# A change to a kernel

A Trainium2 kernel in raw Bass. Each change is traced through the code before it is run; then its result is given, and at the end why.

## The inputs

From the reference program:

~~~python
kernel_name = 'mk_xattn_seq_d2_seqx_r2_97a2a7'
~~~

The reference program's inputs, by name, type and shape:

~~~text
x: float32 [8, 512, 640]
ctx_2048: float32 [8, 77, 1024]
fside_S_0: float32 [512]
L0_xattn_Wq: float32 [640, 640]
L0_xattn_Wk: float32 [640, 1024]
L0_xattn_Wv: float32 [640, 1024]
L0_xattn_Wk_ip: float32 [640, 1024]
L0_xattn_Wv_ip: float32 [640, 1024]
L0_xattn_Wo: float32 [640, 640]
L0_xattn_bo: float32 [640]
L1_xattn_W_q: float32 [640, 640]
L1_xattn_W_k: float32 [1024, 640]
L1_xattn_W_v: float32 [1024, 640]
L1_xattn_W_k_ip: float32 [1024, 640]
L1_xattn_W_v_ip: float32 [1024, 640]
L1_xattn_W_out: float32 [640, 640]
L1_xattn_b_out: float32 [640]
~~~

## The kernel

This version passes the check below. Parts that the changes do not touch are left out, as marked.

~~~python
from contextlib import ExitStack
import concourse.bass as bass
from concourse import mybir
F32 = mybir.dt.float32
F32R = mybir.dt.float32r
I32 = mybir.dt.int32
ALU = mybir.AluOpType
ACT = mybir.ActivationFunctionType
AX = mybir.AxisListType
B, S, C, E_CTX, L = 8, 512, 640, 1024, 77
H = 20
D = C // H
P = 128
N_IP = 4
L_TEXT = L - N_IP
KC = C // P
KE = E_CTX // P
NT = S // P
HG = P // D
G = H // HG
GL = HG * L
SCALE = float(D) ** -0.5
SEM_SCALE = 0.5
EPS = 1e-12
WIN = 96
WIN_IP = WIN + HG * N_IP
E_PAD = WIN - L + 1
E_ROW = NT * GL + E_PAD
TOK = B * L
SLOTS = 10
RSQRT_MAGIC = 0x5F3759DF - (1 << 22)
NEWTON_STEPS = 3
PASSES = ((0, 0), (0, 1), (1, 0))
def program(nc, xT, ctxT, mask, L0_WqT, L0_WkT, L0_WvT, L0_WoT, L0_bo, L1_Wq, L1_Wk, L1_Wv, L1_Wkip, L1_Wvip,
            L1_Wo, L1_bo, outT):
    x1T = nc.dram_tensor("x1T", (B, C, S), F32, kind="Internal").ap()
    keys = [nc.dram_tensor(f"keys{i}", (B, P, 2, G, L), F32, kind="Internal").ap() for i in range(2)]
    values = [nc.dram_tensor(f"values{i}", (TOK, C), F32, kind="Internal").ap() for i in range(2)]
    values_ip = nc.dram_tensor("values_ip", (B * N_IP, C), F32, kind="Internal").ap()
    gram = nc.dram_tensor("gram", (B, L, L), F32, kind="Internal").ap()
    split_weights = [nc.dram_tensor(f"split_weights{i}", (P, 2, KC, C), F32, kind="Internal").ap() for i in range(2)]
    with ExitStack() as ctx:
        sb = lambda name, shape, dt: ctx.enter_context(nc.sbuf_tensor(name, shape, dt))
        wq_hl = sb("wq_hl", [P, 2, KC, C], F32R)
        wo_hl = sb("wo_hl", [P, 2, KC, C], F32R)
        with ExitStack() as early:
            craw = early.enter_context(nc.sbuf_tensor("craw", [P, KE, TOK], F32))
# ... lines 48 to 53 left out
def context_block(nc, ctxT, weights, later_weights, x0, keys, values, values_ip, gram, split_weights, wq_hl, wo_hl, x_hl, craw):
    K0, V0, KIP, VIP, K1, V1 = range(6)
    TB = -(-TOK // P)
    NB_H = B // 2
    HALF = NB_H * L
    NIP = B * N_IP
    KM = (G + 1) // 2
    VC = C // 2
    BANKS = 6
    K_RING = 3
    k_chunks = lambda j: [(j, 0, KM * P), (j, KM * P, C - KM * P)]
    v_chunks = lambda j: [(j, 0, VC), (j, VC, VC)]
    (k0a, k0b), (k1a, k1b) = k_chunks(K0), k_chunks(K1)
    (v0a, v0b), (v1a, v1b), (kipa, kipb), (vipa, vipb) = (v_chunks(j) for j in (V0, V1, KIP, VIP))
    chunks = [k0a, k0b, v0a, kipa, v0b, kipb, vipa, k1a, vipb, k1b, v1a, v1b]
    WQ1, WO1, X0, WQ0, WO0 = "wq1", "wo1", "x0", "wq0", "wo0"
    beside = {k1a: [WQ1], k1b: [WO1], v1a: [X0, WQ0], v1b: [WO0]}
    loads = [chunks[0]]
    for i, chunk in enumerate(chunks):
        loads += chunks[i + 1:i + 2] + beside.get(chunk, [])
    k_parts = lambda load: ((0, KE // 2), (KE // 2, KE)) if load in chunks else ((0, KC // 2 + 1), (KC // 2 + 1, KC))
    ctx_parts = [(0, 0, KE // 2), (0, KE // 2, KE), (1, 0, KE)]
    with ExitStack() as ctx:
        sb = lambda name, shape, dt=F32: ctx.enter_context(nc.sbuf_tensor(name, shape, dt))
        ps = lambda name, shape: ctx.enter_context(nc.psum_tensor(name, shape, F32))
        sem = lambda name: ctx.enter_context(nc.semaphore(name))
# ... lines 80 to 111 left out
        w1_out = [sem(f"w1_out{i}") for i in range(2)]
        def units_of(chunk):
            j, c0, n = chunk
            if j in (K0, K1):
                return [(j, m, h) for h in range(2) for m in range(c0 // P, (c0 + n) // P)]
            return [(j, t, c0) for t in range(1 if j in (KIP, VIP) else TB)]
        units = [u for chunk in chunks for u in units_of(chunk)]
        index = {u: i for i, u in enumerate(units)}
# ... lines 120 to 126 left out
        def read_out(u):
            if u in kindex:
                return k_lo, kindex[u] + 1
            if u[0] == KIP:
                return kip_cp[kip_engine(u)], 1
            return v_cp[vindex[u] % 2], vindex[u] // 2 + 1
        def raw_view(load, q):
            if load in chunks:
                return raw[q % 2][:, 0:KE * load[2]].rearrange("p (k c) -> p k c", k=KE)
            n = S if load == X0 else C
            return raw[q % 2][:, 0:KC * n].rearrange("p (k c) -> p k c", k=KC)
        def split_target(load):
            if load in chunks:
                return whl[chunks.index(load) % 2][:, :, :, 0:load[2]]
            return {WQ1: wq_hl, WO1: wo_hl, X0: x_hl, WQ0: wq_hl, WO0: wo_hl}[load][:]
# ... lines 142 to 144 left out
            def load(q, what, ks=None):
                if what in chunks:
                    j, c0, n = what
                    src = weights[j][:, c0:c0 + n]
                else:
                    src = x0 if what == X0 else later_weights[what]
                dst, src = raw_view(what, q), src.rearrange("(k p) c -> p k c", p=P)
                return pool.dma_start(dst, src) if ks is None else pool.dma_start(dst[:, ks[0]:ks[1]], src[:, ks[0]:ks[1]])
            def load_ctx(i):
                h, k0, k1 = ctx_parts[i]
                pool.dma_start(craw[:, k0:k1, h * HALF:(h + 1) * HALF],
                               ctxT.rearrange("(k p) t -> p k t", p=P)[:, k0:k1, h * HALF:(h + 1) * HALF]).then_inc(ctx_in[i], 16)
# ... lines 157 to 175 left out
        def _(sp):
            def store_k(u):
                i = kindex[u]
                j, m, h = u
                sp.wait_ge(k_lo, i + 1)
                sp.wait_ge(k_hi, i + 1)
                for hl in range(2):
                    sp.dma_start(keys[0 if j == K0 else 1][h * NB_H:(h + 1) * NB_H, :, hl, m, :].rearrange("b p l -> p b l"),
                                 kst[i % K_RING][:, hl, :].bitcast(F32).rearrange("p (b l) -> p b l", l=L)).then_inc(k_out[i % K_RING], 16)
            def store_v(u):
                e, i = vindex[u] % 2, vindex[u] // 2
                j, t, c0 = u
                n = rows_of(j, t)
                sp.wait_ge(v_cp[e], i + 1)
                dst = values_ip if j == VIP else values[0 if j == V0 else 1][t * P:t * P + n, :]
                sp.dma_start(dst[:, c0:c0 + VC], vst[e][i % 2][0:n, :]).then_inc(v_out[e][i % 2], 16)
            for chunk in chunks:
# ... lines 193 to 201 left out
                for i, what in enumerate((WQ1, WO1)):
                    if what in beside.get(chunk, []):
                        sp.wait_ge(w_hi, 2 * loads.index(what) + 2)
                        sp.wait_ge(w_lo, 2 * loads.index(what) + 2)
                        sp.dma_start(split_weights[i], (wq_hl, wo_hl)[i][:].bitcast(F32)).then_inc(w1_out[i], 16)
            for r in range(K_RING):
# ... lines 208 to 215 left out
        def _(act):
            def split_ctx(i):
                h, k0, k1 = ctx_parts[i]
                at = slice(h * HALF, (h + 1) * HALF)
                act.wait_ge(ctx_in[i], 16)
                nc.scalar.activation(chl[:, 0, k0:k1, at], craw[:, k0:k1, at], ACT.Copy).then_inc(c_hi, 1)
            def split(q, part):
                what = loads[q]
                if q == 0:
                    act.wait_ge(first_in[part], 16)
                elif part == 0:
                    act.wait_ge(raw_in[q % 2], 16 * (q // 2 + q % 2))
                if part == 0 and what in chunks and chunks.index(what) >= 2:
                    act.wait_ge(u_ps, jobs_end[chunks[chunks.index(what) - 2]])
                if part == 0 and what == X0:
                    act.wait_ge(g_ps, B)
                    act.wait_ge(c_lo, len(ctx_parts))
                    act.wait_ge(sq_done, 3)
                if part == 0 and what in (WQ0, WO0):
                    act.wait_ge(w1_out[(WQ0, WO0).index(what)], 16)
                k0, k1 = k_parts(what)[part]
                nc.scalar.activation(split_target(what)[:, 0, k0:k1], raw_view(what, q)[:, k0:k1], ACT.Copy).then_inc(w_hi, 1)
            def evac(u):
                act.wait_ge(u_ps, index[u] + 1)
                bank = ups[index[u] % BANKS]
                j = u[0]
                if u in kindex:
                    i = kindex[u]
                    if i >= K_RING:
                        act.wait_ge(k_out[i % K_RING], 32 * (i // K_RING))
                    n = L if j == K0 else L_TEXT
                    nc.scalar.activation(kst[i % K_RING][:, 0, :].rearrange("p (b l) -> p b l", l=L)[:, :, 0:n],
                                         bank[:, 0:HALF].rearrange("p (b l) -> p b l", l=L)[:, :, 0:n],
                                         ACT.Copy).then_inc(k_hi, 1)
                elif j == KIP:
                    nc.scalar.activation(kip[:, u[2]:u[2] + VC], bank[0:NIP, 0:VC], ACT.Copy).then_inc(kip_cp[0], 1)
                else:
                    i, n = vindex[u] // 2, rows_of(j, u[1])
                    if i >= 2:
                        act.wait_ge(v_out[0][i % 2], 16 * (i // 2))
                    nc.scalar.activation(vst[0][i % 2][0:n, :], bank[0:n, 0:VC], ACT.Copy).then_inc(v_cp[0], 1)
            for i in range(2):
                split(0, i)
                split_ctx(i)
            split_ctx(2)
            for i, chunk in enumerate(chunks):
                for what in chunks[i + 1:i + 2] + beside.get(chunk, []):
                    for part in range(2):
                        split(loads.index(what), part)
                for u in units_of(chunk):
                    if u in kindex or u[0] == KIP and kip_engine(u) == 0 or u in vindex and vindex[u] % 2 == 0:
                        evac(u)
                if chunk == v0b:
                    for b in range(B):
                        act.wait_ge(g_ps, b + 1)
                        nc.scalar.activation(gst[:, b, 0:L_TEXT], mps[b % 2][0:L, 0:L_TEXT], ACT.Copy).then_inc(g_cp, 1)
                if chunk == kipb:
                    act.wait_ge(kipT_ps, 1)
                    nc.scalar.activation(kipT[:, 0], mps[1][:, 0:G * NIP].rearrange("p (g t) -> p g t", t=NIP),
                                         ACT.Copy).then_inc(kipT_hi, 1)
        @block.vector
        def _(dve):
            def split_ctx(i):
                h, k0, k1 = ctx_parts[i]
                at = slice(h * HALF, (h + 1) * HALF)
                dve.wait_ge(c_hi, i + 1)
                nc.vector.tensor_tensor(chl[:, 1, k0:k1, at], craw[:, k0:k1, at], chl[:, 0, k0:k1, at].bitcast(F32),
                                        ALU.subtract).then_inc(c_lo, 1)
            def split(q, part):
                what = loads[q]
                dve.wait_ge(w_hi, 2 * q + part + 1)
                k0, k1 = k_parts(what)[part]
                w = split_target(what)
                nc.vector.tensor_tensor(w[:, 1, k0:k1], raw_view(what, q)[:, k0:k1], w[:, 0, k0:k1].bitcast(F32),
                                        ALU.subtract).then_inc(w_lo, 1)
            def evac(u):
                bank = ups[index[u] % BANKS]
                j = u[0]
                if u in kindex:
                    i = kindex[u]
                    _, m, h = u
                    n = L if j == K0 else L_TEXT
                    dve.wait_ge(k_hi, i + 1)
                    view = lambda a: a.rearrange("p (b l) -> p b l", l=L)
                    kv = [view(kst[i % K_RING][:, hl, :]) for hl in range(2)]
                    if j == K1:
                        dve.wait_ge(kipT_lo, 1)
                        for hl in range(2):
                            nc.vector.tensor_copy(
                                kv[hl][:, :, L_TEXT:L],
                                kipT[:, hl, m, h * NB_H * N_IP:(h + 1) * NB_H * N_IP].bitcast(F32).rearrange("p (b n) -> p b n", n=N_IP))
                    nc.vector.tensor_tensor(kv[1][:, :, 0:n], view(bank[:, 0:HALF])[:, :, 0:n],
                                            kv[0][:, :, 0:n].bitcast(F32), ALU.subtract).then_inc(k_lo, 1)
                    return
                dve.wait_ge(u_ps, index[u] + 1)
                if j == KIP:
                    nc.vector.tensor_copy(kip[:, u[2]:u[2] + VC], bank[0:NIP, 0:VC]).then_inc(kip_cp[1], 1)
                else:
                    i, n = vindex[u] // 2, rows_of(j, u[1])
                    if i >= 2:
                        dve.wait_ge(v_out[1][i % 2], 16 * (i // 2))
                    nc.vector.tensor_copy(vst[1][i % 2][0:n, :], bank[0:n, 0:VC]).then_inc(v_cp[1], 1)
            for i in range(2):
                split(0, i)
                split_ctx(i)
            split_ctx(2)
            for i, chunk in enumerate(chunks):
                for what in chunks[i + 1:i + 2] + beside.get(chunk, []):
                    for part in range(2):
                        split(loads.index(what), part)
                if chunk == k0b:
                    dve.wait_ge(c_lo, len(ctx_parts))
                    for hl in range(2):
                        src = chl[:, hl].bitcast(F32).rearrange("p k (b l) -> p k b l", l=L)[:, :, :, L_TEXT:L]
                        nc.vector.tensor_copy(cip[:, hl].rearrange("p k (b n) -> p k b n", n=N_IP), src).then_inc(sq_done, 1)
                    src = craw[:].rearrange("p k (b l) -> p k b l", l=L)[:, :, :, L_TEXT:L]
                    nc.vector.tensor_tensor(cipsq[:].rearrange("p k (b n) -> p k b n", n=N_IP), src, src,
                                            ALU.mult).then_inc(sq_done, 1)
                for u in units_of(chunk):
                    if u in kindex or u[0] == KIP and kip_engine(u) == 1 or u in vindex and vindex[u] % 2 == 1:
                        evac(u)
                if chunk == k0b:
                    dve.wait_ge(norm_ps, 1)
                    nc.vector.tensor_scalar(ripn[:], mps[0][:, 0:NIP], EPS * EPS, None, ALU.max).then_inc(norm_mx, 1)
                if chunk == v0b:
                    dve.wait_ge(norm_r, 1)
                    for b in range(B):
                        dve.wait_ge(g_cp, b + 1)
                        nc.vector.scalar_tensor_tensor(
                            out=gst[:, b, L_TEXT:L], in0=mps[b % 2][0:L, L_TEXT:L], scalar=SEM_SCALE,
                            in1=ripn[0:L, b * N_IP:(b + 1) * N_IP], op0=ALU.mult, op1=ALU.mult).then_inc(g_sc, 1)
                if chunk == kipb:
                    dve.wait_ge(kipT_hi, 1)
# ... lines 349 to 404 left out
def attention_block(nc, xs, split_weights, bias, keys, values, mask, values_ip, gram, wq_hl, wo_hl, x_hl):
    PV_LAG = (6, 7)
    NEWTON = 4 * NEWTON_STEPS
    keys_of = lambda layer: (L, L_TEXT)[layer]
    row_parts = lambda n: [slice(0, n)] if n == L else [slice(0, n - 1), slice(n - 1, n)]
    PARTS = len(row_parts(L_TEXT))
    with ExitStack() as ctx:
        sb = lambda name, shape, dt=F32: ctx.enter_context(nc.sbuf_tensor(f"a_{name}", shape, dt))
        ps = lambda name, shape: ctx.enter_context(nc.psum_tensor(f"a_{name}", shape, F32))
        sem = lambda name: ctx.enter_context(nc.semaphore(f"a_{name}"))
# ... lines 415 to 439 left out
        pT = [sb(f"pT{i}", [P, HG, S]) for i in range(2)]
# ... lines 441 to 443 left out
        o_ps = ps("o_ps", [P, S])
# ... lines 445 to 457 left out
        den_done, rden_done, prob_done = sem("den_done"), sem("rden_done"), sem("prob_done")
        t_ready, t_copied = sem("t_ready"), sem("t_copied")
        pv_ready, o_hi, o_lo = sem("pv_ready"), sem("o_hi"), sem("o_lo")
        y_out = sem("y_out")
        att_done = sem("att_done")
        valip_in, gm_in = sem("valip_in"), sem("gm_in")
        g_ready, prod_done, dot_done, norm_done = sem("g_ready"), sem("prod_done"), sem("dot_done"), sem("norm_done")
        seed_step, newton, dotn_done = sem("seed_step"), sem("newton"), sem("dotn_done")
        ip_step, ip_exp, pip_done = sem("ip_step"), sem("ip_exp"), sem("pip_done")
        it_ready, it_copied = sem("it_ready"), sem("it_copied")
        e_v = [e[:, g, 0:NT * GL].rearrange("p (t h l) -> p t h l", t=NT, h=HG) for g in range(G)]
        xs = [x.rearrange("b (k p) s -> b k p s", p=P) for x in xs]
        def schedule(engine, half):
            half(0, 0, 0, None, 0)
            with engine.Fori(0, (B - 2) // 2) as pair:
                half(2 * pair + 1, 1, 0, 0, 0)
                half(2 * pair + 2, 0, 0, 0, 0)
            half(B - 1, 1, 0, 0, 1)
            half(B, 0, 1, 0, 1)
            with engine.Fori(0, (B - 2) // 2) as pair:
                half(2 * pair + B + 1, 1, 1, 1, 1)
                half(2 * pair + B + 2, 0, 1, 1, 1)
            half(2 * B - 1, 1, 1, 1, None)
            half(2 * B, 0, None, 1, None)
        def of(n, parity, cur, prev, slot, lag, count, stride=1, layers=(0, 1)):
            for back in range(2):
                i, rest = divmod(slot + SLOTS * back - lag, stride)
                layer = prev if back else cur
                if rest == 0 and 0 <= i < count and layer in layers:
                    return n - back, parity ^ back, i, layer
            return None
        def s_unit(*a):
            return of(*a, lag=1, count=2 * G)
        def t_unit(*a):
            return of(*a, lag=4, count=2 * G)
        def pv_unit(*a):
            return of(*a, lag=PV_LAG[0], count=G, stride=2, layers=(0,)) or ip_pv_unit(*a)
        def ip_pv_unit(*a):
            return of(*a, lag=PV_LAG[1], count=G, stride=2, layers=(1,))
        def norm_unit(*a):
            return of(*a, lag=6, count=G, stride=2, layers=(1,))
        def first(m, i=0):
            return isinstance(m, int) and m == 0 and i == 0
        def ring_count(m, par, k):
            return 8 * KC * (m - par) + 16 * ((par * KC + k) // 2 + 1)
        def x_count(m, par, k):
            return ring_count(m, par, k) - 16 * ((KC + 1 - (par * KC + k) % 2) // 2)
        def load_x(sp, m, k, layer, par):
            i = (m - 1) * KC + k
            ring = (par * KC + k) % 2
            if layer == 1:
                sp.wait_ge(out_done[ring], ring_count(m - B, par, k) if isinstance(m, int) else 8 * B * G)
            if not (isinstance(m, int) and i < 2):
                sp.wait_ge(x_hi, i - 1)
                sp.wait_ge(x_lo, i - 1)
            sp.dma_start(xraw[ring][:], xs[layer][m - B * layer, k]).then_inc(x_in[ring], 16)
        def load_res(sp, m, par, c, layer):
            ring = (par * G + c) % 2
            if c >= 2:
                sp.wait_ge(y_out, m * G + c - 1)
            sp.dma_start(res[ring][:], xs[layer][m - B * layer, c]).then_inc(res_in[ring], 16)
        def store_out(sp, m, par, c, layer):
            sp.wait_ge(y_out, m * G + c + 1)
            ring = (par * G + c) % 2
            sp.dma_start(xs[layer + 1][m - B * layer, c], outs[ring][:]).then_inc(out_done[ring], 16)
        def load_w1(sp, i, c):
            sp.wait_ge((qp_ready, op_ready)[i], G * (B - 1) + c + 1)
            cols = slice(c * P, (c + 1) * P)
            sp.dma_start((wq_hl, wo_hl)[i][:, :, :, cols].bitcast(F32), split_weights[i][:, :, :, cols]).then_inc(w1_in[c], 16)
        def load_keys(sp, m, g, layer):
            for j in range(HG):
                rows = slice(j * D, (j + 1) * D)
                sp.dma_start(key_bd[rows, :, g, j * L:(j + 1) * L].bitcast(F32),
                             keys[layer][m - B * layer, rows, :, g, :]).then_inc(key_in[g], 16)
        def load_gram(sp, r):
            for rows in row_parts(L_TEXT):
                sp.dma_start(gm[rows, 0:L], gram[r, rows]).then_inc(gm_in, 16)
        def load_values(sp, m, layer):
            b = m - B * layer
            if isinstance(m, int) and m == B:
                sp.dma_start(val[L_TEXT:L, :], val[WIN - N_IP:WIN, :]).then_inc(val_in, 16)
            for rows in row_parts(keys_of(layer)):
                sp.dma_start(val[rows, :], values[layer].rearrange("(b l) c -> b l c", l=L)[b, rows]).then_inc(val_in, 16)
            if layer == 1:
                vip = values_ip.rearrange("(b n) (g j d) -> b n g j d", n=N_IP, j=HG, d=D)
                for j in range(HG):
                    rows = slice(WIN + j * N_IP, WIN + (j + 1) * N_IP)
                    sp.dma_start(val[rows, :].rearrange("p (g j d) -> p g j d", j=HG, d=D)[:, :, j, :],
                                 vip[b, :, :, j, :]).then_inc(valip_in, 16)
        def values_count(m, layer):
            return 16 * (m + 1) if layer == 0 else 16 * (B + 1) + 16 * PARTS * (m - B + 1)
        def pair_view(u):
            m, par, i, layer = u
            g, tp = divmod(i, 2)
            return e_v[g][:, 2 * tp:2 * tp + 2, :, 0:keys_of(layer)]
        def split_x_lo(pool, n, k, par):
            i = (n - 1) * KC + k
            pool.wait_ge(x_hi, i + 1)
            nc.gpsimd.tensor_tensor(x_hl[:, 1, k, :], xraw[(par * KC + k) % 2][:], x_hl[:, 0, k, :].bitcast(F32),
                                    ALU.subtract).then_inc(x_lo, 1)
        def normalise(pool, m, par, i, layer):
            pool.wait_ge(rden_done, 10 * m + i + 1)
            r = den[:, 1, :].rearrange("p (t h) -> p t h", h=HG)
            v = pair_view((m, par, i, layer))
            nc.gpsimd.tensor_tensor(v, v, r.unsqueeze(3).to_broadcast([P, 2, HG, keys_of(layer)]), ALU.mult).then_inc(prob_done, 1)
        def refine_norm(pool, m, par, g, layer):
            two = (par * G + g) % 2
            i = G * (m - B) + g
            base = NEWTON * i
            pool.wait_ge(seed_step, 3 * i + 3)
            for step in range(NEWTON_STEPS):
                c = base + 4 * step
                if step:
                    pool.wait_ge(newton, c)
                nc.gpsimd.tensor_tensor(yx[two][:], y[two][:], y[two][:], ALU.mult).then_inc(newton, 1)
                pool.wait_ge(newton, c + 1)
                nc.gpsimd.tensor_tensor(yx[two][:], yx[two][:], norm2[two][:], ALU.mult).then_inc(newton, 1)
                pool.wait_ge(newton, c + 2)
                nc.gpsimd.tensor_tensor(yx[two][:], three_halves[:], yx[two][:], ALU.subtract).then_inc(newton, 1)
                pool.wait_ge(newton, c + 3)
                nc.gpsimd.tensor_tensor(y[two][:], y[two][:], yx[two][:], ALU.mult).then_inc(newton, 1)
            pool.wait_ge(newton, base + NEWTON)
            pool.wait_ge(dot_done, HG * i + HG)
            for h in range(HG):
                last = nc.gpsimd.tensor_tensor(dot[two][:, h], dot[two][:, h], y[two][:, h].unsqueeze(2).to_broadcast([P, NT, N_IP]),
                                               ALU.mult)
            last.then_inc(dotn_done, 1)
        block = ctx.enter_context(nc.Block())
        @block.sync
        def _(sp):
# ... lines 588 to 595 left out
            sp.dma_start(mask_c[:], mask).then_inc(small_in, 16)
            def half(n, par, cur, prev, nxt):
                has_cur, has_prev, more = cur is not None, prev is not None, nxt is not None
                for slot in range(SLOTS):
# ... lines 600 to 634 left out
        def _(pool):
            for zeros in (val, gm):
                nc.gpsimd.memset(zeros[:], 0.0).then_inc(zeroed, 1)
            nc.gpsimd.memset(three_halves[:], 1.5).then_inc(consts, 1)
            nc.gpsimd.memset(pip[:, :, 0:WIN], 0.0).then_inc(consts, 1)
            nc.gpsimd.memset(ident[:], 0.0).then_inc(ident_0, 1)
            pool.wait_ge(ident_0, 1)
            nc.gpsimd.affine_select(out=ident[:], in_=ident[:], compare_op=ALU.not_equal, fill=1.0, base=0,
                                    pattern=[[-1, P]], channel_multiplier=1).then_inc(consts, 1)
            nc.gpsimd.memset(e[:, :, NT * GL:E_ROW], 0.0).then_inc(consts, 1)
            def half(n, par, cur, prev, nxt):
                for slot in range(SLOTS):
                    a = (n, par, cur, prev, slot)
                    if u := norm_unit(*a):
                        refine_norm(pool, *u)
                    if u := s_unit(*a):
                        normalise(pool, *u)
                    if (u := of(*a, lag=6, count=G, stride=2, layers=(0,))) and isinstance(u[0], int) and u[0] == B - 1:
                        pool.wait_ge(t_ready, 10 * u[0] + 2 * u[2] + 2)
                        nc.gpsimd.memset(e_v[u[2]][:, :, :, L_TEXT:L], 1.0).then_inc(ones_set, 1)
                    if slot >= 5 and nxt is not None:
                        split_x_lo(pool, n + 1, slot - 5, 1 - par)
            schedule(pool, half)
        @block.scalar
        def _(act):
            def split_x_hi(n, k, par):
                ring = (par * KC + k) % 2
                act.wait_ge(x_in[ring], x_count(n, par, k))
                if k == 0:
                    act.wait_ge(qp_ready, G * n)
                nc.scalar.activation(x_hl[:, 0, k, :], xraw[ring][:], ACT.Copy).then_inc(x_hi, 1)
            def half(n, par, cur, prev, nxt):
                has_cur, has_prev, more = cur is not None, prev is not None, nxt is not None
                for slot in range(SLOTS):
                    a = (n, par, cur, prev, slot)
                    if u := of(*a, lag=5, count=2 * G, layers=(1,)):
                        copy_dot(*u, 1)
                    ipu = ip_pv_unit(*a)
                    if not ipu and (u := pv_unit(*a)):
                        evac_o(*u)
                    u = t_unit(*a)
                    if u:
                        m, mp, i, _ = u
                        g, hp = divmod(i, 2)
                        act.wait_ge(t_ready, 10 * m + i + 1)
                        buf = pT[(mp * G + g) % 2]
                        nc.scalar.activation(buf[0:WIN, 2 * hp:2 * hp + 2, :], t_ps[0:WIN], ACT.Copy).then_inc(t_copied, 1)
                    if ipu:
                        act.wait_ge(it_ready, G * (ipu[0] - B) + ipu[2] + 1)
                        nc.scalar.activation(pT[(ipu[1] * G + ipu[2]) % 2][WIN:WIN_IP, :, :],
                                             o_ps[WIN:WIN_IP, :].unsqueeze(1).to_broadcast([HG * N_IP, HG, S]),
                                             ACT.Copy).then_inc(it_copied, 1)
                    if v := s_unit(*a):
                        m, mp, i, layer = v
                        act.wait_ge(sub_done, 10 * m + i + 1)
                        if layer == 1:
                            g, tp = divmod(i, 2)
                            nc.scalar.activation(att[:, g, 2 * tp:2 * tp + 2],
                                                 s_ps[:, :, 0:GL].rearrange("p b (h l) -> p b h l", l=L)[:, :, :, L_TEXT:L],
                                                 ACT.Copy).then_inc(att_done, 1)
                        nc.scalar.activation(pair_view(v), pair_view(v), ACT.Exp, scale=SCALE).then_inc(exp_done, 1)
                    if ipu:
# ... lines 697 to 699 left out
                    if slot < G and has_cur:
                        act.wait_ge(qp_ready, G * n + slot + 1)
                        nc.scalar.activation(q_hl[:, 0, slot, :], proj_ps[slot % 2][:], ACT.Copy).then_inc(q_hi, 1)
                    if slot >= G and more:
                        split_x_hi(n + 1, slot - G, 1 - par)
                    if v := norm_unit(*a):
                        m, _, g, _ = v
                        act.wait_ge(ip_step, 5 * (G * (m - B) + g) + 3)
                        nc.scalar.activation(fused[:], fused[:], ACT.Exp).then_inc(ip_exp, 1)
            def copy_dot(m, mp, i, layer, hh):
                g, hp = divmod(i, 2)
                r = m - B
                act.wait_ge(prod_done, 20 * r + 2 * i + hh + 1)
                if hp == 0 and hh == 0 and not (isinstance(r, int) and G * r + g < 2):
                    act.wait_ge(ip_step, 5 * (G * r + g - 2) + 1)
                nc.scalar.activation(dot[(mp * G + g) % 2][:, 2 * hp + hh], prod[hh][:, :, L_TEXT:L], ACT.Copy).then_inc(dot_done, 1)
            def evac_o(m, mp, g, layer):
                act.wait_ge(pv_ready, G * m + g + 1)
                nc.scalar.activation(o_hl[mp][:, 0, g, :], o_ps[:], ACT.Copy).then_inc(o_hi, 1)
            schedule(act, half)
        @block.vector
        def _(dve):
            for g in range(G):
                nc.vector.memset(key_bd[:, :, g].bitcast(F32), 0.0).then_inc(keys_zeroed, 1)
            def split_o_lo(m, mp, g, layer):
                dve.wait_ge(o_hi, G * m + g + 1)
                nc.vector.tensor_tensor(o_hl[mp][:, 1, g, :], o_ps[:], o_hl[mp][:, 0, g, :].bitcast(F32),
                                        ALU.subtract).then_inc(o_lo, 1)
            def softmax_front(m, mp, i, layer):
                g, tp = divmod(i, 2)
                LT = keys_of(layer)
                src = s_ps[:, :, 0:GL].rearrange("p b (h l) -> p b h l", l=L)[:, :, :, 0:LT]
                mx = row_max[:].rearrange("p (t h) -> p t h", h=HG)
                dve.wait_ge(s_ready, 10 * m + i + 1)
                nc.vector.tensor_reduce(mx, src, AX.X, ALU.max).then_inc(max_done, 1)
                dve.wait_ge(max_done, 10 * m + i + 1)
                nc.vector.tensor_tensor(pair_view((m, mp, i, layer)), src, mx.unsqueeze(3).to_broadcast([P, 2, HG, LT]),
                                        ALU.subtract).then_inc(sub_done, 1)
            def key_sums(m, mp, i, layer):
                c = 10 * m + i + 1
                dve.wait_ge(exp_done, c)
                nc.vector.tensor_reduce(den[:, 0, :].rearrange("p (t h) -> p t h", h=HG), pair_view((m, mp, i, layer)),
                                        AX.X, ALU.add).then_inc(den_done, 1)
            def key_sums_inverse(m, mp, i, layer):
                c = 10 * m + i + 1
                if not (isinstance(m, int) and c == 1):
                    dve.wait_ge(prob_done, c - 1)
                dve.wait_ge(den_done, c)
                nc.vector.reciprocal(den[:, 1, :], den[:, 0, :]).then_inc(rden_done, 1)
            def context_norm(m, mp, i, layer, hh):
                g, hp = divmod(i, 2)
                h = 2 * hp + hh
                r = m - B
                c = 20 * r + 2 * i + hh + 1
                dve.wait_ge(g_ready, c)
                if hp == 0 and hh == 0 and not (isinstance(r, int) and G * r + g < 2):
                    dve.wait_ge(newton, NEWTON * (G * r + g - 1))
                if not (isinstance(r, int) and c < 3):
                    dve.wait_ge(norm_done, c - 2)
                    dve.wait_ge(dot_done, c - 2)
                nc.vector.tensor_tensor(prod[hh][:], g_ps[:, :, 0:L], e_v[g][:, :, h, :], ALU.mult).then_inc(prod_done, 1)
                dve.wait_ge(prod_done, c)
                nc.vector.tensor_reduce(norm2[(mp * G + g) % 2][:, h, :], prod[hh][:, :, 0:L_TEXT], AX.X, ALU.add).then_inc(norm_done, 1)
            def norm_seed(m, mp, g, layer):
# ... lines 764 to 766 left out
                dve.wait_ge(norm_done, HG * (G * r + g) + HG)
                nc.vector.tensor_scalar(norm2[two][:], norm2[two][:], EPS * EPS, 0.5, ALU.max, ALU.mult).then_inc(seed_step, 1)
                if not (isinstance(r, int) and G * r + g < 2):
                    dve.wait_ge(dotn_done, G * r + g - 1)
# ... lines 771 to 776 left out
            def ip_front(m, mp, g, layer):
                two = (mp * G + g) % 2
                r = m - B
                c = 5 * (G * r + g)
                dve.wait_ge(dotn_done, G * r + g + 1)
                dve.wait_ge(att_done, 10 * r + 2 * g + 2)
                for t in range(NT):
                    last = nc.vector.scalar_tensor_tensor(out=fused[:, t], in0=att[:, g, t], scalar=SCALE, in1=dot[two][:, :, t, :],
                                                          op0=ALU.mult, op1=ALU.add)
                last.then_inc(ip_step, 1)
                dve.wait_ge(ip_step, c + 1)
                nc.vector.tensor_reduce(ip_max[:], fused[:], AX.X, ALU.max).then_inc(ip_step, 1)
                dve.wait_ge(ip_step, c + 2)
                nc.vector.tensor_tensor(fused[:], fused[:], ip_max[:].unsqueeze(3).to_broadcast([P, NT, HG, N_IP]),
                                        ALU.subtract).then_inc(ip_step, 1)
            def ip_back(m, mp, g, layer):
# ... lines 793 to 803 left out
                if not first(r, g):
                    dve.wait_ge(it_ready, G * r + g)
                nc.vector.tensor_tensor(pip[:, :, WIN:WIN_IP].rearrange("p t (h n) -> p t h n", n=N_IP), fused[:],
                                        ip_den[:].unsqueeze(3).to_broadcast([P, NT, HG, N_IP]),
                                        ALU.mult).then_inc(pip_done, 1)
            def half(n, par, cur, prev, nxt):
                has_cur, has_prev, more = cur is not None, prev is not None, nxt is not None
                for slot in range(SLOTS):
                    a = (n, par, cur, prev, slot)
                    ipu = ip_pv_unit(*a)
                    if u := of(*a, lag=5, count=2 * G, layers=(1,)):
                        context_norm(*u, 1)
                    if u := norm_unit(*a):
                        norm_seed(*u)
                    su = s_unit(*a)
                    if su:
                        softmax_front(*su)
                    if not ipu and (u := pv_unit(*a)):
                        split_o_lo(*u)
                    if su:
                        key_sums(*su)
                    u = of(*a, lag=4, count=2 * G, layers=(1,))
                    if u and not ipu:
                        context_norm(*u, 0)
                    if su:
                        key_sums_inverse(*su)
                    if ipu:
                        split_o_lo(*ipu)
                        if u:
                            context_norm(*u, 0)
                    if v := norm_unit(*a):
                        ip_front(*v)
                    if slot < G and has_cur:
                        dve.wait_ge(q_hi, G * n + slot + 1)
                        nc.vector.tensor_tensor(q_hl[:, 1, slot, :], proj_ps[slot % 2][:], q_hl[:, 0, slot, :].bitcast(F32),
                                                ALU.subtract).then_inc(q_lo, 1)
                    if slot >= G and has_prev:
                        m, mp, c = n - 1, 1 - par, slot - G
                        ring = (mp * G + c) % 2
# ... lines 843 to 848 left out
                        nc.vector.scalar_tensor_tensor(out=outs[ring][:], in0=proj_ps[slot % 2][:],
                                                       scalar=bias_c[:, prev, c:c + 1], in1=res[ring][:], op0=ALU.add, op1=ALU.add).then_inc(y_out, 1)
                    if v := norm_unit(*a):
                        ip_back(*v)
            schedule(dve, half)
        @block.tensor
        def _(pe):
            def scores(m, mp, i, layer):
                g, tp = divmod(i, 2)
                c = 10 * m + i
                pe.wait_ge(q_lo, G * m + g + 1)
                if tp == 0:
                    pe.wait_ge(key_in[g], 16 * HG * (m + 1))
                if layer == 1 and not first(m - B, i):
                    pe.wait_ge(att_done, c - 10 * B)
                elif not first(m, i):
                    pe.wait_ge(sub_done, c)
                for b in range(2):
                    t = 2 * tp + b
                    for a, w in PASSES:
                        mm = nc.tensor.matmul(s_ps[:, b, 0:GL], q_hl[:, a, g, t * P:(t + 1) * P], key_bd[:, w, g, :],
                                              start=(a == w == 0), stop=(a == 1))
                mm.then_inc(s_ready, 1)
            def transposes(m, mp, i, layer):
                g, hp = divmod(i, 2)
                c = 10 * m + i
                if hp == 0:
                    pe.wait_ge(prob_done, 10 * m + 2 * g + 2)
                    if isinstance(m, int) and m == B:
                        pe.wait_ge(ones_set, g + 1 if g < 2 else G)
                if not (isinstance(m, int) and c == 0):
                    pe.wait_ge(t_copied, c)
                if first(m, i):
                    pe.wait_ge(consts, 4)
                for hh in range(2):
                    for t in range(NT):
                        at = t * GL + (2 * hp + hh) * L
                        mm = nc.tensor.transpose(t_ps[0:WIN, hh, t * P:(t + 1) * P], e[:, g, at:at + WIN], ident[:])
                mm.then_inc(t_ready, 1)
            def gram_product(m, mp, i, layer, hh):
                g, hp = divmod(i, 2)
                r = m - B
                c = 20 * r + 2 * i + hh
                if hh == 0:
                    pe.wait_ge(t_copied, 10 * m + i + 1)
                    if i == 0:
                        pe.wait_ge(gm_in, 16 * PARTS * (r + 1))
                if not first(r, c):
                    pe.wait_ge(prod_done, c)
                buf = pT[(mp * G + g) % 2]
                for t in range(NT):
                    mm = nc.tensor.matmul(g_ps[:, t, :], buf[0:WIN, 2 * hp + hh, t * P:(t + 1) * P], gm[0:WIN, :],
                                          start=(t == 0), stop=(t == NT - 1), skip_group_check=True)
                mm.then_inc(g_ready, 1)
            def transpose_ip(m, mp, g, layer):
                pe.wait_ge(pip_done, 2 * (G * (m - B) + g) + 2)
                pe.wait_ge(o_lo, G * m + g)
                for t in range(NT):
                    mm = nc.tensor.transpose(o_ps[0:WIN_IP, t * P:(t + 1) * P], pip[:, t, :], ident[:])
                mm.then_inc(it_ready, 1)
            def values_product(m, mp, g, layer):
                pe.wait_ge(t_copied, 10 * m + 2 * g + 2)
                if g == 0:
                    pe.wait_ge(val_in, values_count(m, layer))
                if layer == 1:
                    if g == 0:
                        pe.wait_ge(valip_in, 16 * HG * (m - B + 1))
                    pe.wait_ge(it_copied, G * (m - B) + g + 1)
                elif not first(m, g):
                    pe.wait_ge(o_lo, G * m + g)
                buf = pT[(mp * G + g) % 2]
                rows = (WIN, WIN_IP)[layer]
                for h in range(HG):
                    at = g * P + h * D
                    mm = nc.tensor.matmul(o_ps[h * D:(h + 1) * D, :], val[0:rows, at:at + D], buf[0:rows, h, :],
                                          start=True, stop=True, tile_position=(0, h * D))
                mm.then_inc(pv_ready, 1)
            def project(bank, w, rhs, c, ks, k_of=KC):
                for k in ks:
                    for a, b in PASSES:
                        mm = nc.tensor.matmul(bank[:], w[:, a, k, c * P:(c + 1) * P], rhs[:, b, k, :],
                                              start=(k == 0 and a == b == 0), stop=(k == k_of - 1 and a == 1))
                return mm
            def half(n, par, cur, prev, nxt):
                has_cur, has_prev, more = cur is not None, prev is not None, nxt is not None
                for slot in range(SLOTS):
                    a = (n, par, cur, prev, slot)
                    ipu = ip_pv_unit(*a)
                    if not ipu and (u := pv_unit(*a)):
                        values_product(*u)
                    tu = t_unit(*a)
                    gu = tu if tu and tu[3] == 1 else None
                    if tu:
                        transposes(*tu)
                    if u := s_unit(*a):
                        scores(*u)
                    if ipu:
                        transpose_ip(*ipu)
                    q, o = slot < G and has_cur, slot >= G and has_prev
                    bank = proj_ps[slot % 2]
                    if q:
                        if slot == 0:
                            if not first(n):
                                pe.wait_ge(x_lo, KC * n)
                        if isinstance(n, int) and n == B:
                            pe.wait_ge(w1_in[slot], 16)
                        if slot >= 2:
# ... lines 956 to 958 left out
                    elif o:
                        if slot == G:
                            pe.wait_ge(o_lo, G * n - prev)
                        if slot < G + 2:
                            if has_cur:
                                pe.wait_ge(q_lo, G * n + slot - 1)
                        else:
                            pe.wait_ge(y_out, G * (n - 1) + slot - G - 1)
                        if prev == 1:
                            pe.wait_ge(w1_in[slot - G], 32)
                        args = (bank, wo_hl, o_hl[1 - par], slot - G)
                        ready = op_ready
                    at = (KC + 1) // 2
                    if q or o:
                        project(*args, range(at))
                    if gu:
                        gram_product(*gu, 0)
                    if ipu:
                        values_product(*ipu)
                    if q or o:
                        if o and slot == G and prev == 1:
                            project(*args, range(at, KC - 1))
                            pe.wait_ge(o_lo, G * n)
                            at = KC - 1
                        project(*args, range(at, KC)).then_inc(ready, 1)
                    if gu:
                        gram_product(*gu, 1)
            schedule(pe, half)
def kernel(**inputs):
    import numpy as np
    import concourse.bacc as bacc
    from concourse.bass_utils import run_bass_kernel_spmd
    a = {k: np.asarray(v) for k, v in inputs.items()}
    arrays = {
        "xT": a["x"].transpose(0, 2, 1),
        "ctxT": a["ctx_2048"].reshape(TOK, E_CTX).T,
        "mask": a["fside_S_0"].reshape(NT, P).T,
        "L0_WqT": a["L0_xattn_Wq"].T,
        "L0_WkT": a["L0_xattn_Wk"].T,
        "L0_WvT": a["L0_xattn_Wv"].T,
        "L0_WoT": a["L0_xattn_Wo"].T,
        "L0_bo": a["L0_xattn_bo"].reshape(KC, P).T,
        "L1_Wq": a["L1_xattn_W_q"],
        "L1_Wk": a["L1_xattn_W_k"],
        "L1_Wv": a["L1_xattn_W_v"],
        "L1_Wkip": a["L1_xattn_W_k_ip"],
        "L1_Wvip": a["L1_xattn_W_v_ip"],
        "L1_Wo": a["L1_xattn_W_out"],
        "L1_bo": a["L1_xattn_b_out"].reshape(KC, P).T,
    }
    arrays = {k: np.ascontiguousarray(v) for k, v in arrays.items()}
    nc = bacc.Bacc("TRN2", target_bir_lowering=False, num_devices=1)
    args = {k: nc.dram_tensor(k, v.shape, mybir.dt.from_np(v.dtype), kind="ExternalInput").ap() for k, v in arrays.items()}
    out = nc.dram_tensor("outT", (B, C, S), F32, kind="ExternalOutput").ap()
    program(nc, outT=out, **args)
    r = run_bass_kernel_spmd(nc, [arrays], core_ids=[0])
    return r.results[0]["outT"].transpose(0, 2, 1)
~~~

## The check

Each version is built for the chip and then run in the instruction-level simulator with its race detector on. The run must end, and the outputs must be finite and agree with the reference within bounds. A version can fail by a data race, a semaphore race, a deadlock, NaN or inf, wrong values, a read of memory that it has not written, or a refusal by the build. The simulator fills memory that was never written with NaN and refuses most reads of bytes that still belong to an earlier tile. The race detector takes semaphore waits and drains, with what follows from them, as order. Queue order serves between TensorE's matmuls and transposes, except in the row-tile case below; on another engine it does not order a compute instruction's write after an earlier compute instruction's read, whatever the distance. It also counts as data races, when nothing orders them, two engines on one PSUM bank and 32-partition quadrant, reads included; two matmuls from different row tiles of one tiling mode into one bank and quadrant; and two Pool instructions in which different Q7 cores both read or both write the same 16 partitions, the cores being counted from each operand's start partition. A wait on an engine's compute instruction covers its earlier compute instructions. Most reads of SBUF or PSUM bytes last written under another tensor's name are refused, padding included.

## Change 1, to the kernel above

~~~diff
--- before.py
+++ after.py
@@ -67,7 +67,7 @@
     (v0a, v0b), (v1a, v1b), (kipa, kipb), (vipa, vipb) = (v_chunks(j) for j in (V0, V1, KIP, VIP))
     chunks = [k0a, k0b, v0a, kipa, v0b, kipb, vipa, k1a, vipb, k1b, v1a, v1b]
     WQ1, WO1, X0, WQ0, WO0 = "wq1", "wo1", "x0", "wq0", "wo0"
-    beside = {k1a: [WQ1], k1b: [WO1], v1a: [X0, WQ0], v1b: [WO0]}
+    beside = {v0a: [WQ1], v0b: [WO1], k1a: [X0, WQ0], k1b: [WO0]}
     loads = [chunks[0]]
     for i, chunk in enumerate(chunks):
         loads += chunks[i + 1:i + 2] + beside.get(chunk, [])
@@ -258,11 +258,16 @@
                 split(0, i)
                 split_ctx(i)
             split_ctx(2)
+            def split_both(what):
+                for part in range(2):
+                    split(loads.index(what), part)
             for i, chunk in enumerate(chunks):
-                for what in chunks[i + 1:i + 2] + beside.get(chunk, []):
-                    for part in range(2):
-                        split(loads.index(what), part)
-                for u in units_of(chunk):
+                for what in chunks[i + 1:i + 2]:
+                    split_both(what)
+                for n, u in enumerate(units_of(chunk)):
+                    if n == 3:
+                        for what in beside.get(chunk, []):
+                            split_both(what)
                     if u in kindex or u[0] == KIP and kip_engine(u) == 0 or u in vindex and vindex[u] % 2 == 0:
                         evac(u)
                 if chunk == v0b:
@@ -319,10 +324,12 @@
                 split(0, i)
                 split_ctx(i)
             split_ctx(2)
+            def split_both(what):
+                for part in range(2):
+                    split(loads.index(what), part)
             for i, chunk in enumerate(chunks):
-                for what in chunks[i + 1:i + 2] + beside.get(chunk, []):
-                    for part in range(2):
-                        split(loads.index(what), part)
+                for what in chunks[i + 1:i + 2]:
+                    split_both(what)
                 if chunk == k0b:
                     dve.wait_ge(c_lo, len(ctx_parts))
                     for hl in range(2):
@@ -331,7 +338,10 @@
                     src = craw[:].rearrange("p k (b l) -> p k b l", l=L)[:, :, :, L_TEXT:L]
                     nc.vector.tensor_tensor(cipsq[:].rearrange("p k (b n) -> p k b n", n=N_IP), src, src,
                                             ALU.mult).then_inc(sq_done, 1)
-                for u in units_of(chunk):
+                for n, u in enumerate(units_of(chunk)):
+                    if n == 3:
+                        for what in beside.get(chunk, []):
+                            split_both(what)
                     if u in kindex or u[0] == KIP and kip_engine(u) == 1 or u in vindex and vindex[u] % 2 == 1:
                         evac(u)
                 if chunk == k0b:
@@ -464,7 +474,8 @@
         g_ready, prod_done, dot_done, norm_done = sem("g_ready"), sem("prod_done"), sem("dot_done"), sem("norm_done")
         seed_step, newton, dotn_done = sem("seed_step"), sem("newton"), sem("dotn_done")
         ip_step, ip_exp, pip_done = sem("ip_step"), sem("ip_exp"), sem("pip_done")
-        it_ready, it_copied = sem("it_ready"), sem("it_copied")
+        it_ready = sem("it_ready")
+        it_copied = [sem(f"it_copied{i}") for i in range(2)]
         e_v = [e[:, g, 0:NT * GL].rearrange("p (t h l) -> p t h l", t=NT, h=HG) for g in range(G)]
         xs = [x.rearrange("b (k p) s -> b k p s", p=P) for x in xs]
         def schedule(engine, half):
@@ -560,6 +571,9 @@
             r = den[:, 1, :].rearrange("p (t h) -> p t h", h=HG)
             v = pair_view((m, par, i, layer))
             nc.gpsimd.tensor_tensor(v, v, r.unsqueeze(3).to_broadcast([P, 2, HG, keys_of(layer)]), ALU.mult).then_inc(prob_done, 1)
+        def pip_rows(m, mp, g, layer, two):
+            return (pT[(mp * G + g) % 2][WIN:WIN_IP, 2 * two:2 * two + 2, :],
+                    o_ps[WIN:WIN_IP, :].unsqueeze(1).to_broadcast([HG * N_IP, 2, S]))
         def refine_norm(pool, m, par, g, layer):
             two = (par * G + g) % 2
             i = G * (m - B) + g
@@ -667,8 +681,6 @@
                 has_cur, has_prev, more = cur is not None, prev is not None, nxt is not None
                 for slot in range(SLOTS):
                     a = (n, par, cur, prev, slot)
-                    if u := of(*a, lag=5, count=2 * G, layers=(1,)):
-                        copy_dot(*u, 1)
                     ipu = ip_pv_unit(*a)
                     if not ipu and (u := pv_unit(*a)):
                         evac_o(*u)
@@ -679,11 +691,11 @@
                         act.wait_ge(t_ready, 10 * m + i + 1)
                         buf = pT[(mp * G + g) % 2]
                         nc.scalar.activation(buf[0:WIN, 2 * hp:2 * hp + 2, :], t_ps[0:WIN], ACT.Copy).then_inc(t_copied, 1)
+                    if v := of(*a, lag=5, count=2 * G, layers=(1,)):
+                        copy_dot(*v, 1)
                     if ipu:
                         act.wait_ge(it_ready, G * (ipu[0] - B) + ipu[2] + 1)
-                        nc.scalar.activation(pT[(ipu[1] * G + ipu[2]) % 2][WIN:WIN_IP, :, :],
-                                             o_ps[WIN:WIN_IP, :].unsqueeze(1).to_broadcast([HG * N_IP, HG, S]),
-                                             ACT.Copy).then_inc(it_copied, 1)
+                        nc.scalar.activation(*pip_rows(*ipu, 0), ACT.Copy).then_inc(it_copied[0], 1)
                     if v := s_unit(*a):
                         m, mp, i, layer = v
                         act.wait_ge(sub_done, 10 * m + i + 1)
@@ -820,17 +832,17 @@
                         softmax_front(*su)
                     if not ipu and (u := pv_unit(*a)):
                         split_o_lo(*u)
+                    if ipu:
+                        dve.wait_ge(it_copied[0], G * (ipu[0] - B) + ipu[2] + 1)
+                        nc.vector.tensor_copy(*pip_rows(*ipu, 1)).then_inc(it_copied[1], 1)
                     if su:
                         key_sums(*su)
-                    u = of(*a, lag=4, count=2 * G, layers=(1,))
-                    if u and not ipu:
+                    if u := of(*a, lag=4, count=2 * G, layers=(1,)):
                         context_norm(*u, 0)
                     if su:
                         key_sums_inverse(*su)
                     if ipu:
                         split_o_lo(*ipu)
-                        if u:
-                            context_norm(*u, 0)
                     if v := norm_unit(*a):
                         ip_front(*v)
                     if slot < G and has_cur:
@@ -913,7 +925,8 @@
                 if layer == 1:
                     if g == 0:
                         pe.wait_ge(valip_in, 16 * HG * (m - B + 1))
-                    pe.wait_ge(it_copied, G * (m - B) + g + 1)
+                    for engine in range(2):
+                        pe.wait_ge(it_copied[engine], G * (m - B) + g + 1)
                 elif not first(m, g):
                     pe.wait_ge(o_lo, G * m + g)
                 buf = pT[(mp * G + g) % 2]
@@ -942,8 +955,6 @@
                         transposes(*tu)
                     if u := s_unit(*a):
                         scores(*u)
-                    if ipu:
-                        transpose_ip(*ipu)
                     q, o = slot < G and has_cur, slot >= G and has_prev
                     bank = proj_ps[slot % 2]
                     if q:
@@ -970,7 +981,11 @@
                         ready = op_ready
                     at = (KC + 1) // 2
                     if q or o:
-                        project(*args, range(at))
+                        project(*args, range(1))
+                    if ipu:
+                        transpose_ip(*ipu)
+                    if q or o:
+                        project(*args, range(1, at))
                     if gu:
                         gram_product(*gu, 0)
                     if ipu:
@@ -978,10 +993,12 @@
                     if q or o:
                         if o and slot == G and prev == 1:
                             project(*args, range(at, KC - 1))
+                            if gu:
+                                gram_product(*gu, 1)
                             pe.wait_ge(o_lo, G * n)
                             at = KC - 1
                         project(*args, range(at, KC)).then_inc(ready, 1)
-                    if gu:
+                    if gu and not (o and slot == G and prev == 1):
                         gram_product(*gu, 1)
             schedule(pe, half)
 def kernel(**inputs):
~~~

### Trace

1. Hunks in order.
- a: `beside` moves WQ1 to v0a, WO1 to v0b, X0 and WQ0 to k1a, WO0 to k1b; this changes `loads`, raw ring parity, `w_hi`/`w_lo` counts, `w1_out`.
- b, c: ACT and DVE split the beside loads at unit n == 3 of the chunk instead of before the units.
- d: `it_copied` becomes two semaphores.
- e: `pip_rows` gives two heads of pT rows 96:112, source `o_ps`.
- f: ACT `copy_dot(.,1)` moves after the t copy; ACT copies heads 0:2.
- g: DVE copies heads 2:4; `context_norm(*u, 0)` now precedes `key_sums_inverse` and `split_o_lo(*ipu)`.
- h: `values_product` waits on both `it_copied`.
- i: PE `transpose_ip` moves after `project(range(1))`; at slot G with prev == 1, `gram_product(*gu, 1)` moves before the `o_lo` wait.

2. Constants: D=32, HG=4, G=5, KC=5, KE=8, TB=ceil(616/128)=5, KM=3. New loads: k0a0, k0b1, v0a2, kipa3, WQ1 4, v0b5, kipb6, WO1 7, vipa8, k1a9, vipb10, X0 11, WQ0 12, k1b13, v1a14, WO0 15, v1b16. Units: v0a and v0b 5, k1a 6, k1b 4 (m=3,4 × h=0,1). Each reaches n == 3. Both engines split in `loads` order: next chunk, then beside. So `w_hi` at 2q+part+1 still names load q, and `raw_in` at `16 * (q // 2 + q % 2)` depends on q only.

3. Cycle in the context block? In k1a ACT runs split(vipb), evacuations 0..2, then split(X0), which waits on `g_ps >= B`, `c_lo`, `sq_done >= 3`. The `sq_done` increments come in k0b. ACT's v0b section already waits on `g_ps, b + 1` up to B, earlier in its stream. split(WQ0) waits `w1_out[0] >= 16`: SP stores WQ1 in chunk v0a after `w_lo >= 10`, which DVE gives at n == 3 of v0a. split(WO0) needs the WO1 store at v0b, `w_lo >= 16`, also earlier. PE's unit 3 needs chunk weights split in the previous iteration. The Pool load loop and PE's context code are left out. No cycle shows in the printed lines.

4. X0 overwrite. The X0 waits suggest `x_hl` shares bytes with context data; the allocation in `program` is left out. Readers of `craw` printed are covered by `c_lo` and `sq_done`; the gram is covered by `g_ps`. These do not depend on the chunk. DVE's write of the low half follows `w_hi`.

5. Slot map in layer 1, unit g, ip slot s=2g+7 (odd): t units i=s-4=2g+3, lag-5 unit i=2g+2, s unit i=s-1. For g=0: slot 7; g=1: 9; g=2,3,4: slots 1,3,5 of the next half. At odd slots, context_norm(i=s-5, hh=1), then context_norm(i=s-4, hh=0).

6. PSUM `o_ps` quadrant 3 (partitions 96:112). PE `transpose_ip` writes, increments `it_ready`; ACT reads after `it_ready`; DVE reads after `it_copied[0]`, so the two readers are ordered; PE `values_product` writes after both semaphores. ACT `evac_o` follows `pv_ready`; DVE `split_o_lo` follows `o_hi`; the next `transpose_ip` waits `o_lo >= G*m+g`. Counts: each semaphore gains one per ip unit; m=8,g=0 waits 1, m=15,g=4 waits 40. The Trainium skill, "PSUM — Partial Sum Buffer", allows VectorE reads and demands bank × quadrant separation, which this chain gives.

7. DVE write of pT rows 96:112, heads 2:4. Prior reader: `values_product` of unit g-2, same buffer. It precedes this unit's `transpose_ip` on PE, and the wait on `it_ready` covers earlier PE instructions; DVE inherits it through `it_copied[0]`. Gram and t copies use rows 0:96. Both operands start at partition 96; the copy is fp32 to fp32.

8. Deadlock at odd slot 7 (g=0, q false, o true). PE order: transposes(i=3), scores(i=6), project, transpose_ip, project, gram(3,0), values_product, project, gram(3,1). DVE order: context_norm(2,1), softmax_front(6), copy, key_sums, context_norm(3,0), inverse, split_o_lo. ACT order: t copy(3), copy_dot(2,1), ip copy, Exp(6), lines 697 to 699 (left out), and what follows.
- DVE copy needs ACT's ip copy, needing `it_ready`, `prod_done` of (2,1): earlier.
- key_sums needs Exp, needing `sub_done`: earlier.
- context_norm(3,0): c=7 waits `g_ready >= 7` (gram(3,0), needs `prod_done >= 6`, met) and `dot_done >= 5`, that is copy_dot(2,0), unit of slot 6.
- split_o_lo needs `o_hi` from evac_o of the ip unit, after `pv_ready`.
The place of `copy_dot(.,0)` is unprinted. In the old code DVE put context_norm(u,0) after split_o_lo, and ACT's evac_o after `pv_ready`. copy_dot(3,0) needs `prod_done >= 7`, now given earlier, so either ACT order resolves. gram(3,1) needs `prod_done >= 7`: met.

9. Slot 5 with prev == 1: ip unit g=4 of m=n-1; gu is i=1 of cur. PE: `pe.wait_ge(o_lo, G*n - prev)`, project, transpose_ip, gram(1,0), values_product, project(3,4), gram(1,1), wait `o_lo >= G*n`. gram(1,1) needs context_norm(1,0), which DVE now runs before split_o_lo and which needs only gram(1,0). With cur None at n=2B, gu is None and both branches skip. At n=B, prev is 0, and the last branch runs gram(.,1). Exactly one call per slot.

10. Moved copy_dot(.,1). With hp == 0, hh == 1 there is no `ip_step` wait, but hh=0 of the same unit came earlier on ACT with it. At even slot 6: t copy(2) waits `t_ready`, needing `prob_done >= 4` and `t_copied >= 2`, none behind copy_dot(1,1). refine_norm waits `dot_done >= 4`, from this copy_dot; normalise follows it on Pool, and the t copy in front needs prob_done of units 2,3 (slots 3,4). At slot 7, hp=1 has no `prob_done` wait. At slot 6 the order relative to `ip_exp` is unchanged. `prod[1]` rewrite waits `dot_done >= c-2`. No cycle.

11. Moved transpose_ip sits inside a `proj_ps` accumulation group; it writes `o_ps`, a separate PSUM tensor of 512 fp32, a full bank. gram_product already sits inside such groups into `g_ps`; the group flags of `proj_ps` belong to another bank. All row tiles start at 0. Its waits `pip_done` and `o_lo >= G*m+g` come from earlier slots. At slot 1, 3 the project needs `x_lo` or earlier `q_lo`, not dependent on this ip unit.

12. DVE neighbours: context_norm(u,0) now precedes `key_sums_inverse`, which waits `den_done`; disjoint buffers. In non-ip slots this order existed. Its `newton` wait applies for hp == 0, even slots only. `g_ps` rewrite by gram(.,1) waits `prod_done`. The `den[:,0]` rewrite and reciprocal keep their order.

13. Raw ring: load q writes raw[q%2]; the Pool waits are left out. WQ1 write of `wq_hl` has no earlier reader. `whl` reuse waits on `u_ps`, by chunk index, unchanged. PE's `w_lo` waits for a chunk are unprinted.

14. Weighing: no fault shows in the printed lines. The riskiest new access is DVE's read of `o_ps[96:112]` beside ACT and PE, closed by `dve.wait_ge(it_copied[0], ...)` and the double wait in `values_product`. The remaining risk is the earlier X0 split into `x_hl`, whose storage is unprinted, and the Pool load order. The version is expected to pass.

Verdict before the run: it passes the check (chance of passing: 66 in 100).

### Result

The version passed the check.

## Why change 1 passed

A near version failed with a data race:

~~~text
PsumBankConflict: PSUM bank conflict (core 0): DVE READ(a_o_ps) and the earlier Activation READ(a_o_ps) both use PSUM bank 6, partitions 96-127, and nothing orders them: the earlier instruction is Activation instruction #389 and engine DVE is only synchronized with Activation instructions through #386.
Prior Instruction I-4968 : ACT Activation wait:S[a_it_ready]>=1 out=[dt.float32@a_pT0_set+196608:[[2048, 16], [1, 1024]]] in=[dt.float32@a_o_ps_set+49152:[[512, 16], [0, 2], [1, 512]], 0, 1, 0] func=ActivationFunctionType.Copy  update:S[a_it_copied0]++1
[cut]
~~~

From that version to this one:

~~~diff
--- before.py
+++ after.py
@@ -834,5 +834,5 @@
                         split_o_lo(*u)
                     if ipu:
-                        dve.wait_ge(it_ready, G * (ipu[0] - B) + ipu[2] + 1)
+                        dve.wait_ge(it_copied[0], G * (ipu[0] - B) + ipu[2] + 1)
                         nc.vector.tensor_copy(*pip_rows(*ipu, 1)).then_inc(it_copied[1], 1)
                     if su:
~~~

The change adds a second reader of `o_ps[WIN:WIN_IP, :]`, partitions 96 to 111. ScalarE copies it into heads 0:2 of `pT`, and VectorE copies it into heads 2:4. In the earlier kernel ScalarE alone made this copy for all four heads.

The deciding rule is in the Trainium skill, "PSUM — Partial Sum Buffer": two engines on one bank and 32-partition quadrant at once collide, reads against reads included, and readers can get wrong data. The message applies the same rule.

In the near version both engines waited only on `it_ready`. That orders each copy after `transpose_ip`, but not one copy after the other. The message names the pair: the DVE read of `a_o_ps` and I-4968, in bank 6, partitions 96-127. I-4968 waits on `a_it_ready>=1`, reads at offset 49152 = 96 × 512, writes 1024 = 2 × 512 elements per partition and increments `a_it_copied0`.

The line `dve.wait_ge(it_copied[0], G * (ipu[0] - B) + ipu[2] + 1)` holds VectorE until that copy completes, and it inherits the `it_ready` order. `values_product` waits on both `it_copied` semaphores before rewriting `o_ps`. The later reads in `evac_o` and `split_o_lo` are ordered by `o_hi`. A run on the chip: not run.

The trace in hindsight. Step 6 decided it: it ordered the two `o_ps` readers by `it_copied[0]`, the line the near version lacked.

Step 5 is false where the indices wrap. "i=s-4=2g+3" gives 11 for g=4, but the unit at slot 5 is i=1 of the current half, as step 9 has it. Likewise "i=2g+2" at g=4 and "i=s-1" at g=2 give 10, and the true unit is i=0 of the current half. At g=3 and g=4 the latter gives 12 and 14, and the true units are i=2 and i=4 of the current half.

Step 9 is false where it says that context_norm(1,0) needs only gram(1,0): `dve.wait_ge(dot_done, c - 2)` also asks for copy_dot(0,0), and there is a wait on `norm_done`. The pass shows that these waits make no cycle.

Steps 3, 4, 8, 10, 11 and 13 rested on left-out lines: Pool loads, `x_hl` storage (a guess), `copy_dot(.,0)`, the q-projection waits, PE's context waits. The pass settles, for the simulator, the doubts on the earlier X0 split and the Pool load order.

To carry over. When a copy out of PSUM is split between ScalarE and VectorE within one bank and quadrant, check that one reader is ordered after the other's completion, for example by a wait on its semaphore, rather than both only after the producer's, and that the next TensorE write to that bank and quadrant is ordered after both.
